# A change to a kernel

A Trainium2 kernel in raw Bass. Each change is traced through the code before it is run; then its result is given, and at the end why.

## The inputs

From the reference program:

~~~python
kernel_name = 'mk_prb_d2_jaxref_r8_2739e7'
~~~

The reference program's inputs, by name, type and shape:

~~~text
L0_attn_hidden_states: float32 [4, 512, 256]
L0_attn_w_qkv: float32 [768, 256]
L0_attn_b_qkv: float32 [768]
L0_attn_w_out: float32 [256, 256]
L0_attn_b_out: float32 [256]
L0_ffn_gate_weight: float32 [16, 256]
L0_ffn_w_gate: float32 [16, 256, 176]
L0_ffn_w_up: float32 [16, 256, 176]
L0_ffn_w_down: float32 [16, 176, 256]
L0_ffn_ws_gate: float32 [256, 352]
L0_ffn_ws_up: float32 [256, 352]
L0_ffn_ws_down: float32 [352, 256]
L1_attn_w_qkv: float32 [384, 256]
L1_attn_b_qkv: float32 [384]
L1_attn_w_out: float32 [256, 256]
L1_attn_b_out: float32 [256]
L1_ffn_W1: float32 [7, 256, 256]
L1_ffn_Wg: float32 [7, 256, 256]
L1_ffn_W2: float32 [7, 256, 256]
L1_ffn_Ws1: float32 [256, 256]
L1_ffn_Wsg: float32 [256, 256]
L1_ffn_Ws2: float32 [256, 256]
L1_ffn_gate_w: float32 [256, 7]
L1_ffn_gate_b: float32 [7]
L1_ffn_biases: float32 [7]
~~~

## The kernel

This version passes the check below. Parts that the changes do not touch are left out, as marked.

~~~python
import concourse.bass as bass
from concourse import mybir
from contextlib import ExitStack
P = 128
B, S, H = 4, 512, 256
T = B * S
TT = T // P
KH = H // P
QT = S // P
E0, TOP0, F0, FS0 = 16, 4, 176, 352
E1, TOP1, F1 = 7, 3, 256
NE, TOP, F = (E0, E1), (TOP0, TOP1), (F0, F1)
NPAIR = tuple(-(-(T * k // P + e - 1) // 2) for e, k in zip(NE, TOP))
PAD = 4 * P
ROWS = tuple(-(-2 * n * P // PAD) * PAD for n in NPAIR)
HX = H + 2
WD = 2 * KH * P + H
# ... lines 18 to 20 left out
WE1 = KH * 2 * WD
NCH1 = (E1 + 1) * KH
# ... lines 23 to 26 left out
AW1 = KH * (H + 2 * NG * HD) + KH * H + KH * (E1 + 1)
NJ = T // P
CF0 = P + 1 + E0 * E0 + E1 * E1 + R
# ... lines 30 to 32 left out
BF = 6 + 3 + 2 * E1 + 2 * H
def program(nc, x_in, aw0_in, aw1_in, ws0_in, moe0_in, moe1_in, pad_in, const_in, bias_in, out):
# ... lines 35 to 37 left out
    with ctx:
# ... lines 39 to 43 left out
        SM, M = 4096, 6688
# ... lines 45 to 70 left out
        def areas(l, cols):
            e, k = NE[l], TOP[l]
            shapes = {"r8": [TT, 8], "m8": [TT, 8], "i8": [TT, 8], "fi": [TT, k], "oh": [TT, k, e], "mask": [TT, e],
                      "tmp": [TT, k, e], "scan0": [25, e], "scan1": [25, e], "base": [TT, e], "cmpb": [2 * NPAIR[l] * e]}
# ... lines 75 to 81 left out
        wexp = [place("wexp0", M, [P, E0 * WE0], f32r), place("wexp1", M, [P, E1 * WE1], f32r)]
        ws_raw = place("ws_raw", M, [P, NFS0, WD])
        w_shared = [[place(f"wsh0_{f}", work0 + 2 * WD * f, [P, 2, WD], f32r) for f in range(NFS0)],
                    [place(f"wsh1_{f}", c, [P, 2, WD], f32r) for f, c in enumerate((xt1 + 8192, on1 + 4104))]]
        stage0 = place("stage0", stg0, [P, 3, WR0])
        stage1 = place("stage1", M + 34912, [P, 4, WD])
# ... lines 88 to 110 left out
        before, ones = const[:, CF0:CF0 + P], const[:, CF0 + P:CF0 + 2 * P]
# ... lines 112 to 118 left out
        gate_b, route_b = bias[:, 9:9 + E1], bias[:, 9 + E1:9 + 2 * E1]
        bo = [bias[:, BF - (2 - i) * H:BF - (1 - i) * H] for i in range(2)]
# ... lines 121 to 142 left out
        (w1_hi, w1_lo), _ = attention_weights(1, AW1, H + 2 * NG * HD, E1 + 1)
# ... lines 144 to 170 left out
        s_dve, s_xb, s_ve, s_rt = sem("s_dve"), sem("s_xb"), sem("s_ve"), sem("s_rt")
        s_xn, s_xnT, s_xh, s_xl = sem("s_xn"), sem("s_xnT"), sem("s_xh"), sem("s_xl")
# ... lines 173 to 176 left out
        a_cx, a_ch, a_cl, a_o, a_y = (sem(n) for n in ("a_cx", "a_ch", "a_cl", "a_o", "a_y"))
        f_gu, f_s, f_h, f_hi, f_lo, f_dn, f_y = (sem(n) for n in ("f_gu", "f_s", "f_h", "f_hi", "f_lo", "f_dn", "f_y"))
# ... lines 179 to 183 left out
        m_raw, m_whi, m_wlo, m_ps = [sem(f"m_raw{i}") for i in range(4)], sem("m_whi"), sem("m_wlo"), sem("m_ps")
# ... lines 185 to 189 left out
        def pairs(l, n):
            return n + l * NPAIR[0]
        def pairs_by_two(l, step, n):
            return step * (n + l * (NPAIR[0] // 2))
# ... lines 194 to 202 left out
            return 2 * (n + l * TOP0)
        def sums(l, b):
            return b if l == 0 else B - 1 + b
        b_pj, b_kv, b_hi, b_lo, b_vt, b_va = (sem(n) for n in ("b_pj", "b_kv", "b_hi", "b_lo", "b_vt", "b_va"))
        b_qd, b_kd, b_sn, b_mx = (sem(n) for n in ("b_qd", "b_kd", "b_sn", "b_mx"))
        b_m1, b_m2, b_mt, b_qm, b_st, b_ex = (sem(n) for n in ("b_m1", "b_m2", "b_mt", "b_qm", "b_st", "b_ex"))
        b_km = sem("b_km")
        b_pv, b_ot, b_ox, b_rc, b_on, b_nt = (sem(n) for n in ("b_pv", "b_ot", "b_ox", "b_rc", "b_on", "b_nt"))
        b_nh, b_nl, b_o, b_y = (sem(n) for n in ("b_nh", "b_nl", "b_o", "b_y"))
        xg = [nc.dram_tensor(f"xg{l}", (ROWS[l], HX), f32, kind="Internal").ap() for l in range(2)]
        yk = [nc.dram_tensor(f"yk{l}", (TOP[l] * T + PAD, H), f32, kind="Internal").ap() for l in range(2)]
        block = ctx.enter_context(nc.Block())
        SPLIT_A0, SPLIT_A1 = 1, 3
        BY_DVE = (5, 6, 7, 8, 10, 12, 14, 15)
        def low_ready(engine, e):
            if e in BY_DVE:
# ... lines 219 to 224 stand in the diff
            return ((0, 2), (3, 0), (6, 7), (4, 5))[b][k] if layer == 1 else 2 * b + k
        def routes(b, s):
            return isinstance(b, int) and b == 0 and s == NG
        def turns(s, following):
            never = QT * R
            if s == NG + 1:
                return {"maxima": 1, "project": never, "values": 4, "outputs": 14}
            if following and NG - 3 <= s < NG:
                return {"maxima": 1, "project": 13, "values": never, "outputs": 11}
            return {"maxima": 1, "project": never, "values": never, "outputs": 14}
        @block.sync
        def _(sp):
            for b in range(B):
                sp.dma_start(x[:, b * QT:(b + 1) * QT, :],
                             x_in[b * S:(b + 1) * S, :].rearrange("(p t) h -> p t h", t=QT)).then_inc(s_x[b], 16)
            sp.dma_start(const[:], const_in).then_inc(s_c, 16)
# ... lines 241 to 244 left out
            for l in range(2):
                n = ROWS[l] // PAD
                sp.dma_start(xg[l].rearrange("(n p) h -> n p h", p=PAD),
                             pad_in[l * PAD:(l + 1) * PAD, :].unsqueeze(0).broadcast_to([n, PAD, HX])).then_inc(m_init, 16)
# ... lines 249 to 269 left out
            for j in range(2, NPAIR[0]):
                load_pair(0, j)
                for e in more.get(j, ()):
# ... lines 273 to 279 left out
            for i in range(2):
                sp.wait_ge(m_st[i], pairs_by_two(0, 32, NPAIR[0] // 2))
# ... lines 282 to 304 left out
                    sp.wait_ge(b_qm, u - 1)
                else:
                    sp.wait_ge(b_km, u + 1)
                sp.dma_start(qs[u % 2][0:24 * R, :].bitcast(f32),
                             qc[g % 4 * 32:g % 4 * 32 + 32, g // 4].bitcast(f32)).then_inc(b_qd, 16)
            for u in range(B * NG):
                stack_keys(u)
                stack_queries(u)
            def load_weights(n):
                if n >= 4:
                    sp.wait_ge(m_wlo, n - 3)
                sp.dma_start(stage1[:, n % 4, :], moe1_in[n * P:(n + 1) * P, :]).then_inc(m_raw[n % 4], 16)
            for n in range(4):
                load_weights(n)
            sp.wait_ge(m_scat, scattered(1, 16 * TT * TOP1))
# ... lines 320 to 330 stand in the diff
                sp.wait_ge(m_st[i], pairs_by_two(1, 32, len(range(i, NPAIR[1], 2))))
            for b in range(B):
                for k in range(TOP1):
                    load_results(1, b, k)
            for b in range(B):
                sp.wait_ge(f_y, batches(1, b + 1))
                sp.wait_ge(m_fin, b + 1)
                sp.dma_start(out[b * S:(b + 1) * S, :].rearrange("(p t) h -> p t h", t=QT),
                             x[:, b * QT:(b + 1) * QT, :]).then_inc(s_out, 16)
            sp.wait_ge(s_out, 16 * B)
        @block.gpsimd
        def _(pool):
            nc.gpsimd.memset(zero[:, 0:1], 0.0).then_inc(s_zero, 1)
            nc.gpsimd.memset(zero[:, 1:2], -0.5).then_inc(s_zero, 1)
            pool.wait_ge(s_zero, 2)
            def high(o, i):
                return nc.gpsimd.tensor_tensor(o, i, zero[:, 0:1].broadcast_to([P, i.shape[1]]), ALU.add)
            def root(layer, b):
                pool.wait_ge(s_ve, layer * B + b + 1)
                nc.gpsimd.tensor_tensor(rs[:, 2, b * QT:(b + 1) * QT], rs[:, 0, b * QT:(b + 1) * QT],
# ... lines 351 to 360 stand in the diff
                    pool.wait_ge(m_slot, layers(l, 1))
                    pool.wait_ge(m_init, 2 * 16)
                    pool.wait_ge(s_xn, (l + 1) * TT)
                if t == 0:
                    if k:
                        pool.wait_ge(m_scat, scattered(l, 16 * TT * k))
                    def column(n):
                        return xn[l][:, :, H + n:H + n + 1].rearrange("p t o -> p (t o)")
                    nc.gpsimd.tensor_tensor(column(0), token, choice[:, k:k + 1].broadcast_to([P, TT]), ALU.add).then_inc(m_dc, 1)
                    high(column(1), wk[l][:].rearrange("p (t k) -> p t k", k=TOP[l])[:, :, k]).then_inc(m_dc, 1)
                    pool.wait_ge(m_dc, choices(l, k + 1))
                at = t * TOP[l] + k
                nc.gpsimd.indirect_dma_start(xg[l], bass.IndirectOffsetOnAxis(ap=slot[l][:, at:at + 1], axis=0),
                                             xn[l][:, t, :], None).then_inc(m_scat, 16)
            def results(l, j):
                pool.wait_ge(m_ix, pairs(l, j + 1))
                pool.wait_ge(m_y, pairs(l, j + 1))
                for i in range(2):
                    nc.gpsimd.indirect_dma_start(yk[l], bass.IndirectOffsetOnAxis(ap=dest[:, j % 8, i:i + 1], axis=0),
                                                 yb[l][:, j % 2, i, :], None).then_inc(m_st[j % 2], 16)
            def low_expert(e):
                w, r = expert0(e), stage0[:, e % 3, :]
                pool.wait_ge(w_hi, e + 1)
                down = slice(WR0 - H, WR0)
                nc.gpsimd.tensor_tensor(w[:, down], r[:, down], w[:, down].bitcast(f32), ALU.subtract)
                nc.gpsimd.tensor_tensor(w[:, WR0:WE0], r[:, 0:WE0 - WR0], w[:, 0:WE0 - WR0].bitcast(f32),
                                        ALU.subtract).then_inc(w_pool, 1)
            def add_results(b):
                pool.wait_ge(m_yg[b], 16 * (TOP0 + TOP1))
                nc.gpsimd.tensor_tensor(yg[1][b][:, 1], yg[1][b][:, 1], yg[1][b][:, 2], ALU.add).then_inc(m_ps, 1)
            for f in range(NFS0):
                pool.wait_ge(m_wsh, f + 1)
# ... lines 393 to 399 stand in the diff
                    low_expert(early[n])
                dispatch(0, n)
            low_expert(9)
            low_expert(11)
            more = {0: (13,)}
            for j in range(NPAIR[0]):
# ... lines 406 to 440 stand in the diff
        def _(pe):
            def mm3(o, w_hi, w_lo, x_hi, x_lo, first, last):
                nc.tensor.matmul(o, w_hi, x_hi, start=first, stop=False)
                nc.tensor.matmul(o, w_hi, x_lo, start=False, stop=False)
                return nc.tensor.matmul(o, w_lo, x_hi, start=False, stop=last)
            def tokens_t(layer, b):
                pe.wait_ge(s_xn, layer * TT + (b + 1) * QT)
                for k in range(KH):
                    for t in range(QT):
                        ins = nc.tensor.transpose(psum[:, xt_bank(layer, b, k), t * P:(t + 1) * P],
                                                  xn[layer][:, b * QT + t, k * P:(k + 1) * P], ident)
                    ins.then_inc(s_xnT, 1)
            def logits(layer, b, o):
                gate_hi, gate_lo = (w0_hi[2], w0_lo[2]) if layer == 0 else (w1_hi[2], w1_lo[2])
                tok = slice(b * S, (b + 1) * S)
                for k in range(KH):
                    ins = mm3(o, gate_hi[k], gate_lo[k], xt_hi[layer][:, k, tok], xt_lo[layer][:, k, tok], k == 0, k == KH - 1)
                ins.then_inc(s_lg, 1)
            def logits_by_token(layer):
                pe.wait_ge(s_lt, (layer + 1) * B)
                for b in range(B):
                    for t in range(QT):
                        ins = nc.tensor.transpose(psum[:, 4 + b, t * P:(t + 1) * P], lt[layer][:, b, t * P:(t + 1) * P],
                                                  ident)
                ins.then_inc(s_lx, 1)
            def to_tokens(bank, y_hi, y_lo, w_hi, w_lo, first, last):
                for t in range(QT):
                    tok = slice(t * P, (t + 1) * P)
                    ins = mm3(psum[:, bank + t // 2, (t % 2) * H:(t % 2 + 1) * H], y_hi[:, tok], y_lo[:, tok],
                              w_hi, w_lo, first and t % 2 == 0, last and t % 2 == 1)
# ... lines 471 to 476 left out
            def shared_up(l, j, nf):
# ... lines 478 to 481 left out
                for c in range(2):
                    for i in range(KH):
                        col = slice((c * KH + i) * P, (c * KH + i + 1) * P)
                        ins = mm3(psum[:, 2 * c + j % 2, :], w_shared[l][f][:, 0, col], w_shared[l][f][:, 1, col],
                                  xt_hi[l][:, i, tok], xt_lo[l][:, i, tok], i == 0, i == KH - 1)
                ins.then_inc(f_gu, 1)
            def shared_down(l, j, nf):
# ... lines 489 to 492 left out
                to_tokens(6, hs_hi[l][:, j % 4, :], hs_lo[l][:, j % 4, :], w_shared[l][f][:, 0, WC:WD], w_shared[l][f][:, 1, WC:WD],
# ... lines 494 to 503 left out
            def pair_up(l, j, off):
# ... lines 505 to 508 left out
                for i in range(2):
                    o = psum[:, 2 * (j % 2) + i, 0:width]
                    for c in range(KH):
                        at = (c * width, WR0 + c * width) if l == 0 else (2 * c * WD, (2 * c + 1) * WD)
                        hi, lo = (wexp[l][:, bass.ds(off[i] + a, width)] for a in at)
# ... lines 514 to 526 left out
            def pair_down(l, j, off):
# ... lines 528 to 530 left out
                for i in range(2):
                    o = psum[:, 6, i * H:(i + 1) * H]
                    hi, lo = ([q[l][:, j % 2, i * KH + c, :] for c in range(KH)] for q in (hbh, hbl))
                    if l == 0:
                        w = [wexp[0][:, bass.ds(off[i] + a, H)] for a in (WR0 - 2 * H, WE0 - H, WR0 - H)]
# ... lines 536 to 540 left out
                    else:
                        for c in range(KH):
                            w = [wexp[1][:, bass.ds(off[i] + ((2 * c + q) * WD + 2 * F1), H)] for q in range(2)]
# ... lines 544 to 547 left out
            def experts_ready(l, j):
                for e in (2 * j, 2 * j + 1):
                    if e < NE[l]:
                        if l == 0:
                            low_ready(pe, e)
                        else:
                            pe.wait_ge(m_wlo, KH * (e + 1))
            def routed(l, banks_free):
                offs = {}
                for j in range(NPAIR[l] + 2):
                    if j == 0:
                        banks_free(4)
                        pair_t(l, 0)
                    if j + 1 < NPAIR[l]:
                        pair_t(l, j + 1)
                    if j < NPAIR[l]:
                        offs[j] = [pe.value_load(eid[0:1, 2 * j + i:2 * j + i + 1], min_val=0,
                                                 max_val=(NE[l] - 1) * (WE0, WE1)[l]) for i in range(2)]
                        experts_ready(l, j)
                        if j < 2:
                            banks_free(2 * j)
                        pair_up(l, j, offs[j])
                    if 0 <= j - 1 < NPAIR[l]:
                        hidden_t(l, j - 1)
                    if j >= 2:
                        if j == 2:
                            banks_free(6)
                        pair_down(l, j - 2, offs[j - 2])
# ... lines 576 to 591 left out
            def attention0(b, last):
                pe.wait_ge(a_lo, b * 4 + 4)
                for t in range(QT):
                    if t == 2:
                        pe.wait_ge(a_y, b + 1)
# ... lines 597 to 602 left out
                if not last:
                    project0(0, 4, b + 1, 4)
                for t in range(QT):
                    pe.wait_ge(a_p, b * QT + (t + 1))
                    if not last:
# ... lines 608 to 611 left out
                if not last:
# ... lines 613 to 619 left out
                if not last:
# ... lines 621 to 653 left out
            def after_attention0(bank):
                if bank == 2:
                    pe.wait_ge(a_y, B + 1)
            routed(0, after_attention0)
            pe.wait_ge(m_y, pairs(0, NPAIR[0]))
# ... lines 659 to 705 left out
            def stage(b, s, last, early={}):
                front, back = not (last and s == NG), s >= 1
                following = not last and s >= 1
                turn = turns(s, following)
                for i in range(QT * R):
# ... lines 711 to 718 left out
                    if i == turn["maxima"] and back:
                        if s == 2:
                            pe.wait_ge(b_on, b * NG + 1)
                        if not last and s in (NG - 2, NG - 1, NG):
# ... lines 723 to 751 left out
            def sequence(b, last):
                for s in range(2, NG + (1 if last else 2)):
                    stage(b, s, last)
                if last:
# ... lines 756 to 806 left out
            def after_outputs(bank):
                pe.wait_ge(b_y, bank // 2 + 1)
            routed(1, after_outputs)
            pe.wait_ge(m_wlo, NCH1)
            pe.wait_ge(m_h, pairs(1, NPAIR[1]))
            shared_up(1, 0, NFS1)
            shared_up(1, 1, NFS1)
            pe.wait_ge(m_y, pairs(1, NPAIR[1]))
# ... lines 815 to 819 left out
        def _(act):
            def copy(o, i):
                return nc.scalar.copy(o, i)
            def high_parts(layer, b):
                for k in range(KH):
                    act.wait_ge(s_xnT, layer * 2 * B + b * KH + k + 1)
                    copy(xt_hi[layer][:, k, b * S:(b + 1) * S], psum[:, xt_bank(layer, b, k), :]).then_inc(s_xh, 1)
            def normalised(layer, b):
                act.wait_ge(s_nm, layer * B + b + 1)
                for t in range(b * QT, (b + 1) * QT):
                    nc.scalar.activation(xn[layer][:, t, 0:H], x[:, t, :], ACT.Identity, scale=rs[:, 4, t:t + 1],
                                         bias=rs[:, 7, t:t + 1]).then_inc(s_xn, 1)
            def logits(layer, b, o):
                act.wait_ge(s_lg, layer * B + b + 1)
                copy(lt[layer][:, b, :], o).then_inc(s_lt, 1)
# ... lines 835 to 843 left out
            def high_expert(e):
                w, r = expert0(e), stage0[:, e % 3, :]
                act.wait_ge(w_raw[e % 3], 16 * (e // 3 + 1))
                copy(w[:, 0:WR0 - H], r[:, 0:WR0 - H])
                nc.scalar.activation(w[:, WR0 - H:WR0], r[:, WR0 - H:WR0], ACT.Identity, scale=upper).then_inc(w_hi, 1)
# ... lines 849 to 873 left out
            def routed(l, weights):
                pair_high(l, 0)
                for j in range(NPAIR[l] + 2):
                    if j + 1 < NPAIR[l]:
                        pair_high(l, j + 1)
                    if j < NPAIR[l]:
                        pair_silu(l, j)
                    if 0 <= j - 1 < NPAIR[l]:
                        hidden_high(l, j - 1)
                    if j >= 2:
                        pair_out(l, j - 2)
                    weights(j)
# ... lines 886 to 904 left out
            def attention0(b, last):
# ... lines 906 to 909 left out
                if not last:
                    projections(b + 1, 4)
                else:
                    high_expert(7)
# ... lines 914 to 916 left out
                if not last:
# ... lines 918 to 921 left out
                if not last:
# ... lines 923 to 925 left out
            for f in range(NFS0):
                copy(w_shared[0][f][:, 0, :], ws_raw[:, f, :]).then_inc(m_wsh, 1)
            for b in range(B):
                logits(0, b, psum[:, 2 * b, :])
            gating_exp(E0, 1, TT)
            shared(0, NFS0)
            act.wait_ge(s_c, 32)
            projections(0, 0)
            values_projected(0, 4)
            values_by_key0(0)
            act.wait_ge(m_wsl, NFS0)
            high_expert(0)
            for b in range(B - 1):
                attention0(b, False)
                if b < 2:
                    high_expert(2 * b + 1)
                    high_expert(2 * b + 2)
            act.wait_ge(a_pj, 6 * B)
            high_expert(5)
# ... lines 945 to 957 stand in the diff
            routed(0, more_experts)
            act.wait_ge(s_split, SPLIT_A1)
            for i in range(2):
                act.wait_ge(m_st[i], pairs_by_two(0, 32, NPAIR[0] // 2))
            for b in range(B):
                for k in (2, 3):
                    r = k * T + b * S
                    act.dma_start(yg[0][b][:, k], yk[0][r:r + S, :].rearrange("(p t) h -> p t h", t=QT)).then_inc(m_yg[b], 16)
            for n in range(2):
                copy(qs[n], zero[:, 0:1].broadcast_to([P, S])).then_inc(b_km, 1)
            for n in range(4):
                copy(km[n], max_rows.unsqueeze(2).broadcast_to([P, R, S])).then_inc(b_km, 1)
            def compact(n, b1, o, at):
                act.wait_ge(b_pj, b1 * 3 + (at + 1))
                if not (isinstance(b1, int) and b1 == 0):
# ... lines 973 to 990 left out
            def stage(b, s, last):
                back, following = s >= 1, not last and s >= 1
                if s >= 2:
                    outputs(b, s - 2)
                for t in range(QT):
                    if isinstance(b, int) and (b, s, t) == (0, 2, 1):
                        gating_exp(E1, 2, TT)
# ... lines 998 to 1007 left out
                if last and s == NG:
# ... lines 1009 to 1025 left out
            for b in range(1, B - 1):
                for s in range(2, NG + 2):
                    stage(b, s, False)
            for s in range(2, NG + 1):
                stage(B - 1, s, True)
            def weights_high(n):
                act.wait_ge(m_raw[n % 4], 16 * (n // 4 + 1))
                if n >= 10:
                    act.wait_ge(b_o, B)
                if n < E1 * KH:
                    o = wexp[1][:, n * 2 * WD:n * 2 * WD + WD]
                else:
                    o = w_shared[1][n - E1 * KH][:, 0, :]
                copy(o, stage1[:, n % 4, :]).then_inc(m_whi, 1)
            act.wait_ge(m_scat, scattered(1, 16 * TT * TOP1))
            for n in range(2 * B):
# ... lines 1042 to 1051 stand in the diff
            shared(1, NFS1)
        @block.vector
        def _(dve):
            v = nc.vector
            done = [0]
            def then(ins):
                done[0] += 1
                ins.then_inc(s_dve, 1)
                dve.wait_ge(s_dve, done[0])
            def moments(layer, b):
                for t in range(b * QT, (b + 1) * QT):
                    ins = v.bn_stats(st[:, t, :], x[:, t, :])
                then(ins)
                for t in range(b * QT, (b + 1) * QT):
                    ins = v.bn_aggr(mv[:, t, :], st[:, t, :])
                then(ins)
                tiles = slice(b * QT, (b + 1) * QT)
                v.tensor_scalar(rs[:, 0, tiles], mv[:, tiles, 1], EPS, None, ALU.add).then_inc(s_ve, 1)
            def root(layer, b):
                tiles = slice(b * QT, (b + 1) * QT)
                ve, r0, t1, rstd = (rs[:, i, tiles] for i in (0, 2, 3, 4))
                dve.wait_ge(s_rt, layer * B + b + 1)
                then(v.tensor_tensor(t1, r0, r0, ALU.mult))
                then(v.tensor_tensor(t1, t1, ve, ALU.mult))
                then(v.tensor_scalar(t1, t1, -0.5, 1.5, ALU.mult, ALU.add))
# ... lines 1077 to 1079 left out
            def low_parts(layer, b):
                for k in range(KH):
                    dve.wait_ge(s_xh, layer * 2 * B + b * KH + k + 1)
                    tok = slice(b * S, (b + 1) * S)
                    v.tensor_tensor(xt_lo[layer][:, k, tok], psum[:, xt_bank(layer, b, k), :], xt_hi[layer][:, k, tok].bitcast(f32),
                                    ALU.subtract).then_inc(s_xl, 1)
            def take_logits(layer, ne):
                dve.wait_ge(s_lx, layer + 1)
                logits = psum[:, 4:8, :].rearrange("p b (t e) -> p (b t) e", e=P)[:, :, 0:ne]
                if layer == 0:
                    v.tensor_copy(lg[:, :, 0:ne], logits).then_inc(s_lc, 1)
                else:
                    v.tensor_tensor(lg[:, :, 0:ne], logits, gate_b.unsqueeze(1).broadcast_to([P, TT, ne]),
                                    ALU.add).then_inc(s_lc, 1)
                dve.wait_ge(s_lc, layer + 1)
            def add_to_tokens(tiles, bank):
                return v.tensor_tensor(x[:, tiles, :], x[:, tiles, :],
                                       psum[:, bank:bank + 2, :].rearrange("p c (t h) -> p (c t) h", h=H), ALU.add)
# ... lines 1098 to 1103 left out
            def exponents(l):
                e = NE[l]
                then(v.reduce_max(mx1, lg[:, :, 0:e], AX.X))
                v.tensor_tensor(pr[:, :, 0:e], lg[:, :, 0:e], mx1.unsqueeze(2).broadcast_to([P, TT, e]),
                                ALU.subtract).then_inc(s_ex, 1)
            def mask_steps(l):
# ... lines 1110 to 1121 left out
                note(v.tensor_tensor(p, p, mx1.unsqueeze(2).broadcast_to([P, TT, e]), ALU.mult))
                yield
                noted()
                if l == 1:
                    note(v.tensor_tensor(r8[:, :, 0:e], p, route_b.unsqueeze(1).broadcast_to([P, TT, e]), ALU.add))
# ... lines 1127 to 1139 left out
                note(v.tensor_tensor(oh[:].rearrange("p t k e -> p (t k) e"),
                                     fi[:].rearrange("p t k -> p (t k)").unsqueeze(2).broadcast_to([P, TT * k, e]),
                                     numbers[:, 0:e].unsqueeze(1).broadcast_to([P, TT * k, e]), ALU.is_equal))
# ... lines 1143 to 1155 left out
            def slot_steps(l):
                e, k, q, nb = NE[l], TOP[l], rt[l], 2 * NPAIR[l]
# ... lines 1158 to 1162 left out
                for n, d in enumerate((1, 2, 4, 8)):
                    a, c = scan[n % 2], scan[(n + 1) % 2]
                    note(v.tensor_tensor(c[:, 8:25, :], a[:, 8:25, :], a[:, 8 - d:25 - d, :], ALU.add))
# ... lines 1166 to 1168 left out
                note(v.tensor_tensor(cb, cnt.unsqueeze(2).broadcast_to([P, e, NJ]),
                                     fills.unsqueeze(1).broadcast_to([P, e, NJ]), ALU.is_gt))
# ... lines 1171 to 1176 left out
                note(v.tensor_tensor(ce, low[l].rearrange("p (a b) -> p a b", b=e),
                                     nblk.unsqueeze(1).broadcast_to([P, e, e]), ALU.mult))
# ... lines 1179 to 1183 left out
                note(v.tensor_tensor(base[:], base[:], scan[0][:, 8:24, :], ALU.add))
                yield
                noted()
                note(v.scalar_tensor_tensor(out=base[:], in0=first_block.unsqueeze(1).broadcast_to([P, TT, e]),
                                            scalar=float(P), in1=base[:], op0=ALU.mult, op1=ALU.add))
                yield
                noted()
                note(v.tensor_tensor(tmp[:], oh[:], base[:].unsqueeze(2).broadcast_to([P, TT, k, e]), ALU.mult))
# ... lines 1192 to 1198 left out
                note(v.tensor_tensor(tmp[:], oh[:], p.unsqueeze(2).broadcast_to([P, TT, k, e]), ALU.mult))
# ... lines 1200 to 1205 left out
                if l == 1:
# ... lines 1207 to 1212 left out
                    note(v.tensor_tensor(weight, weight, sm1.unsqueeze(2).broadcast_to([P, TT, k]), ALU.mult))
# ... lines 1214 to 1216 left out
                note(v.tensor_tensor(at, blocks[0:1, 0:nb].unsqueeze(2).broadcast_to([1, nb, e]),
                                     first_block[0:1].unsqueeze(1).broadcast_to([1, nb, e]), ALU.is_ge))
# ... lines 1219 to 1223 left out
                v.tensor_scalar(eid[0:1, 0:nb], small[0:1, 0:nb], -1.0, float((WE0, WE1)[l]),
                                ALU.add, ALU.mult).then_inc(m_slot, 1)
                dve.wait_ge(m_slot, layers(l, 1))
                yield
            def shared(l, nf, between):
# ... lines 1229 to 1232 left out
                for j in range(B * nf):
# ... lines 1234 to 1239 left out
                    v.tensor_tensor(hs_lo[l][:, j % 4, :], hhs[l][:, j % 2, :], hs_hi[l][:, j % 4, :].bitcast(f32),
                                    ALU.subtract).then_inc(f_lo, 1)
# ... lines 1242 to 1249 left out
            def pair_low(l, j):
                dve.wait_ge(m_xh, pairs(l, j + 1))
                v.tensor_tensor(xbl[l][:, j % 2].rearrange("p c t -> p (c t)"), psum[:, 4, :],
                                xbh[l][:, j % 2].rearrange("p c t -> p (c t)").bitcast(f32), ALU.subtract).then_inc(m_xl, 1)
# ... lines 1254 to 1260 left out
                v.tensor_tensor(hb[l][:, :, 0:F[l]], sgb[l][:, :, 0:F[l]], g[:, :, F[l]:2 * F[l]], ALU.mult).then_inc(m_h, 1)
            def hidden_low(l, j):
                dve.wait_ge(m_hh, pairs(l, j + 1))
                v.tensor_tensor(hbl[l][:, j % 2].rearrange("p c t -> p (c t)"), psum[:, 5, :],
                                hbh[l][:, j % 2].rearrange("p c t -> p (c t)").bitcast(f32), ALU.subtract).then_inc(m_hl, 1)
            def routed(l, weights):
                pair_index(l, 0)
                pair_low(l, 0)
                for j in range(NPAIR[l] + 1):
                    if j + 1 < NPAIR[l]:
                        pair_index(l, j + 1)
                        pair_low(l, j + 1)
                    if j < NPAIR[l]:
                        pair_hidden(l, j)
                    if j >= 1:
                        hidden_low(l, j - 1)
# ... lines 1277 to 1282 stand in the diff
                    noted()
                    note(v.tensor_tensor(x[:, tiles, :], x[:, tiles, :], yg[0][b][:, k], ALU.add))
                if b:
                    dve.wait_ge(m_ps, sums(0, b))
                    noted()
                    note(add_to_tokens(tiles, bank))
                noted()
            def combine1(b):
                dve.wait_ge(f_y, batches(1, b + 1))
                dve.wait_ge(m_ps, sums(1, b + 1))
                for k in range(2):
                    noted()
                    note(v.tensor_tensor(x[:, b * QT:(b + 1) * QT, :], x[:, b * QT:(b + 1) * QT, :], yg[1][b][:, k], ALU.add))
                    if k == 0:
                        yield
                noted()
            def projections(b1, o0):
                for n in range(4):
                    dve.wait_ge(a_hi, b1 * 4 + (n + 1))
                    v.scalar_tensor_tensor(out=qk_lo[:, n, :], in0=psum[:, o0 + n, :], scalar=bq0[:, n:n + 1],
                                           in1=qk_hi[:, n, :].bitcast(f32), op0=ALU.add, op1=ALU.subtract).then_inc(a_lo, 1)
            for b in range(B):
                dve.wait_ge(s_x[b], 16)
                moments(0, b)
                if b >= 1:
                    root(0, b - 1)
            low_parts(0, 0)
            root(0, B - 1)
            low_parts(0, 1)
            dve.wait_ge(s_wh, 1)
            v.tensor_tensor(awr[0][:, AW0:2 * AW0], raw0[:], awr[0][:, 0:AW0].bitcast(f32),
                            ALU.subtract).then_inc(s_split, 1)
            low_parts(0, 2)
            low_parts(0, B - 1)
            take_logits(0, E0)
            exponents(0)
            to_mask, to_slots = mask_steps(0), slot_steps(0)
            def routing0(j, half):
                if j < 6:
                    for _ in range(4):
                        next(to_mask, None)
                if j == 7 and half == 0:
                    place_totals(0, 4)
# ... lines 1326 to 1332 stand in the diff
            dve.wait_ge(f_y, batches(0, B))
            dve.wait_ge(s_c, 32)
            projections(0, 0)
            def values_by_key0(b1):
                for c in range(2):
                    dve.wait_ge(a_vh, b1 * 2 + (c + 1))
                    v.tensor_tensor(v_lo[:, 2 * c:2 * c + 2, :], psum[:, 6 + c, :].rearrange("p (t h) -> p t h", h=H),
                                    v_hi[:, 2 * c:2 * c + 2, :].bitcast(f32), ALU.subtract).then_inc(a_vl, 1)
            def attention0(b, last):
                for t in range(QT):
                    dve.wait_ge(a_sc, b * QT + (t + 1))
                    v.reduce_max(sm[:, 0, t:t + 1], psum[:, t, :], AX.X).then_inc(a_m, 1)
                    dve.wait_ge(a_m, b * QT + (t + 1))
                    v.tensor_scalar(sm[:, 1, t:t + 1], sm[:, 0, t:t + 1], -1.0 / 16.0, None, ALU.mult).then_inc(a_n, 1)
                for t in range(QT):
                    dve.wait_ge(a_e, b * QT + (t + 1))
# ... lines 1349 to 1356 stand in the diff
                    dve.wait_ge(a_ph, b * QT + (t + 1))
                    q = slice(t * P, (t + 1) * P)
# ... lines 1359 to 1364 stand in the diff
                    dve.wait_ge(a_ch, b * 2 + (c + 1))
                    v.tensor_tensor(c_lo[:, c, :], psum[:, c, :], c_hi[:, c, :].bitcast(f32), ALU.subtract).then_inc(a_cl, 1)
                if not last:
                    values_by_key0(b + 1)
                dve.wait_ge(a_o, b + 1)
                add_to_tokens(bass.ts(b, QT), 2).then_inc(a_y, 1)
            v.memset(sm[:, 3, 0:1], 0.0).then_inc(a_y, 1)
            values_by_key0(0)
            def low_expert(e):
                w, r = expert0(e), stage0[:, e % 3, :]
                dve.wait_ge(w_hi, e + 1)
                down = slice(WR0 - H, WR0)
                v.tensor_tensor(w[:, down], r[:, down], w[:, down].bitcast(f32), ALU.subtract)
                v.tensor_tensor(w[:, WR0:WE0], r[:, 0:WE0 - WR0], w[:, 0:WE0 - WR0].bitcast(f32),
                                ALU.subtract).then_inc(w_dve, 1)
# ... lines 1380 to 1391 stand in the diff
            combine0(0, 0)
            moments(1, 0)
            root(1, 0)
            combine0(1, 4)
            low_parts(1, 0)
            moments(1, 1)
            root(1, 1)
            def clear():
                then(v.memset(va[:], 0.0))
                v.memset(va[:, :, :, HD:HD + 1], 1.0)
                then(v.memset(mz[:].bitcast(mybir.dt.uint32), 0))
            NP = NG * QT * R
            def compact(n, b1, o, at):
                dve.wait_ge(b_hi, b1 * 3 + (at + 1))
                if n < 2:
                    v.scalar_tensor_tensor(out=qc[:, n, 2, :], in0=o, scalar=bq1[:, n:n + 1],
                                           in1=qc[:, n, 0, :].bitcast(f32), op0=ALU.add, op1=ALU.subtract).then_inc(b_lo, 1)
                else:
                    v.tensor_tensor(kc[:, 1, :], kv[:], kc[:, 0, :].bitcast(f32), ALU.subtract).then_inc(b_lo, 1)
# ... lines 1411 to 1414 left out
            def normalise(b, g):
                dve.wait_ge(b_ox, b * NG + (g + 1))
                o = psum[:, 0, :].rearrange("p (q c) -> p q c", c=32)
                v.reciprocal(rec[:].unsqueeze(2), o[:, :, HD:HD + 1]).then_inc(b_rc, 1)
                dve.wait_ge(b_rc, b * NG + (g + 1))
                v.tensor_tensor(on[:, bass.ts(b, QT), g * 32:(g + 1) * 32].rearrange("p t (r d) -> p t r d", d=HD),
                                o[:, :, 0:HD].rearrange("p (t r) d -> p t r d", r=R),
                                rec[:].rearrange("p (t r) -> p t r", r=R).unsqueeze(3).broadcast_to([P, QT, R, HD]),
                                ALU.mult).then_inc(b_on, 1)
            def stage(b, s, last, early={}):
                front, following = not (last and s == NG), not last and s >= 1
                turn = turns(s, following)
                first = isinstance(b, int) and b == 0
                for i in range(QT * R):
# ... lines 1429 to 1436 left out
                    if i == turn["maxima"] + 1 and s >= 1:
                        dve.wait_ge(b_mt, b * NG + s)
                        v.tensor_tensor(qm[(s - 1) % 2], psum[:, 0, :], qs[(s - 1) % 2].bitcast(f32),
                                        ALU.add).then_inc(b_qm, 1)
# ... lines 1441 to 1447 left out
                if front:
# ... lines 1449 to 1455 left out
                    v.scalar_tensor_tensor(out=z[:, :, :, 1], in0=m, scalar=-1.0, in1=z[:, :, :, 0].bitcast(f32),
                                           op0=ALU.mult, op1=ALU.subtract).then_inc(b_m2, 1)
# ... lines 1458 to 1469 left out
            take_logits(1, E1)
            exponents(1)
            for s in range(1, NG + 2):
                stage(0, s, False)
            for _ in to_slots1:
                pass
                pass
            for b in range(1, B - 1):
                for s in range(2, NG + 2):
                    stage(b, s, False)
            for s in range(2, NG + 1):
                stage(B - 1, s, True)
            normalise(B - 1, NG - 1)
            dve.wait_ge(m_scat, scattered(1, 16 * TT * TOP1))
            for n in range(2 * B):
                dve.wait_ge(b_nh, n + 1)
# ... lines 1486 to 1497 stand in the diff
                        yield
                    v.memset(rs[:, 7, b:b + 1], 0.0).then_inc(m_fin, 1)
                    yield
            to_tokens = all_results()
            def add_results(j, half):
                if j >= 3 and j % 2:
                    next(to_tokens, None)
            shared(1, NFS1, add_results)
            for _ in to_tokens:
                pass
def kernel(**inputs):
    import numpy as np
    import concourse.bacc as bacc
    from concourse.bass_utils import run_bass_kernel_spmd
    a = {k: np.ascontiguousarray(v) for k, v in inputs.items()}
# ... lines 1513 to 1540 left out
    experts1 = np.concatenate([a["L1_ffn_W1"], a["L1_ffn_Wg"], a["L1_ffn_W2"]], 2).reshape(E1 * KH * P, WD)
# ... lines 1542 to 1558 left out
    for e in range(E1):
        const[:, P + 1 + E0 * E0 + e * E1:P + 1 + E0 * E0 + e * E1 + e] = 1.0
    bias = np.concatenate([columns(a["L0_attn_b_qkv"]), columns(a["L1_attn_b_qkv"]),
                           np.broadcast_to(a["L1_ffn_gate_b"], (P, E1)),
                           np.broadcast_to(a["L1_ffn_biases"], (P, E1)),
                           np.broadcast_to(a["L0_attn_b_out"], (P, H)),
                           np.broadcast_to(a["L1_attn_b_out"], (P, H))], 1)
# ... lines 1566 to 1575 left out
    return r.results[0]["out_0"].reshape(B, S, H)
~~~

## The check

Each version is built for the chip and then run in the instruction-level simulator with its race detector on. The run must end, and the outputs must be finite and agree with the reference within bounds. A version can fail by a data race, a semaphore race, a deadlock, NaN or inf, wrong values, a read of memory that it has not written, or a refusal by the build. The simulator fills memory that was never written with NaN and refuses most reads of bytes that still belong to an earlier tile. The race detector takes semaphore waits and drains, with what follows from them, as order. Queue order serves between TensorE's matmuls and transposes, except in the row-tile case below; on another engine it does not order a compute instruction's write after an earlier compute instruction's read, whatever the distance. It also counts as data races, when nothing orders them, two engines on one PSUM bank and 32-partition quadrant, reads included; two matmuls from different row tiles of one tiling mode into one bank and quadrant; and two Pool instructions in which different Q7 cores both read or both write the same 16 partitions, the cores being counted from each operand's start partition. A wait on an engine's compute instruction covers its earlier compute instructions. Most reads of SBUF or PSUM bytes last written under another tensor's name are refused, padding included.

## Change 1, to the kernel above

~~~diff
--- before.py
+++ after.py
@@ -219,6 +219,11 @@
                 engine.wait_ge(w_dve, BY_DVE.index(e) + 1)
             else:
                 engine.wait_ge(w_pool, sum(n not in BY_DVE for n in range(e + 1)))
+        def chunk(n):
+            if n < E1 * KH:
+                w = wexp[1][:, n * 2 * WD:(n + 1) * 2 * WD]
+                return w[:, 0:WD], w[:, WD:2 * WD]
+            return w_shared[1][n - E1 * KH][:, 0, :], w_shared[1][n - E1 * KH][:, 1, :]
         def expert0(e):
             return wexp[0][:, e * WE0:(e + 1) * WE0]
         def xt_bank(layer, b, k):
@@ -320,11 +325,11 @@
             sp.wait_ge(b_nt, 2 * B)
             load_pair(1, 0)
             load_pair(1, 1)
-            for n in range(4, 10):
+            for n in range(4, 12):
                 load_weights(n)
             for j in range(2, NPAIR[1]):
                 load_pair(1, j)
-                for n in (2 * j + 6, 2 * j + 7):
+                for n in (2 * j + 8, 2 * j + 9):
                     if n < NCH1:
                         load_weights(n)
             for i in range(2):
@@ -351,10 +356,8 @@
                                         zero[:, 1:2].broadcast_to([P, QT]), ALU.pow).then_inc(s_rt, 1)
             for b in range(B):
                 root(0, b)
-            def add_bias(layer):
-                pool.wait_ge(s_xn, (layer + 1) * TT)
-                nc.gpsimd.tensor_tensor(x[:], x[:], bo[layer].unsqueeze(1).broadcast_to([P, TT, H]),
-                                        ALU.add).then_inc(s_xb, 1)
+            def add_bias(layer, t):
+                nc.gpsimd.tensor_tensor(x[:, t, :], x[:, t, :], bo[layer], ALU.add).then_inc(s_xb, 1)
             def dispatch(l, n):
                 k, t = n // TT, n % TT
                 if n == 0:
@@ -393,7 +396,6 @@
                 nc.gpsimd.tensor_tensor(w_shared[0][f][:, 1, :], ws_raw[:, f, :], w_shared[0][f][:, 0, :].bitcast(f32),
                                         ALU.subtract).then_inc(m_wsl, 1)
             pool.wait_ge(s_c, 32)
-            add_bias(0)
             early = {0: 0, 20: 1, 24: 2, 44: 3, 48: 4}
             for n in range(TT * TOP0):
                 if n in early:
@@ -406,35 +408,30 @@
                 results(0, j)
                 for e in more.get(j, ()):
                     low_expert(e)
-                if j == 16:
+                if j == 2:
+                    pool.wait_ge(a_y, B + 1)
+                if 2 <= j < 2 + TT:
+                    add_bias(0, j - 2)
+                if j == 18:
                     for i, c in enumerate((slice(0, AWA), slice(AWA, AW1))):
                         pool.wait_ge(s_wh, 2 + i)
                         nc.gpsimd.tensor_tensor(awr[1][:, AW1 + c.start:AW1 + c.stop], raw1[i][:],
                                                 awr[1][:, c].bitcast(f32), ALU.subtract).then_inc(s_split, 1)
             for b in range(B):
                 root(1, b)
-            def chunk(n):
-                if n < E1 * KH:
-                    w = wexp[1][:, n * 2 * WD:(n + 1) * 2 * WD]
-                    return w[:, 0:WD], w[:, WD:2 * WD]
-                return w_shared[1][n - E1 * KH][:, 0, :], w_shared[1][n - E1 * KH][:, 1, :]
             for b in range(B):
                 for g in range(NG):
                     pool.wait_ge(b_mt, b * NG + g + 1)
-                    if b == 0 and g == 1:
-                        add_bias(1)
                     u = b * NG + g - 12
                     if 0 <= u < TT:
                         for i in range(TOP1):
                             dispatch(1, u * TOP1 + i)
-            for n in range(NCH1):
-                w_high, w_low = chunk(n)
-                pool.wait_ge(m_whi, n + 1)
-                nc.gpsimd.tensor_tensor(w_low, stage1[:, n % 4, :], w_high.bitcast(f32), ALU.subtract).then_inc(m_wlo, 1)
-                if n >= 12:
-                    results(1, n - 12)
-            for j in range(NCH1 - 12, NPAIR[1]):
+            for j in range(NPAIR[1]):
                 results(1, j)
+                if j == 2:
+                    pool.wait_ge(b_y, B)
+                if 2 <= j < 2 + TT:
+                    add_bias(1, j - 2)
             for b in range(B):
                 add_results(b)
         @block.tensor
@@ -945,13 +942,11 @@
             high_expert(6)
             attention0(B - 1, True)
             act.wait_ge(a_o, B)
-            high_expert(8)
             act.wait_ge(m_scat, scattered(0, 16 * TT * TOP0))
-            high_expert(9)
             def more_experts(j):
-                for e in {0: (10, 11), 1: (12, 13), 2: (14,), 3: (15,)}.get(j, ()):
+                for e in {0: (8, 9), 1: (10, 11), 2: (12, 13), 3: (14,), 4: (15,)}.get(j, ()):
                     high_expert(e)
-                if j == 18:
+                if j == 20:
                     act.wait_ge(s_raw, 3 * 16)
                     for i, c in enumerate((slice(0, AWA), slice(AWA, AW1))):
                         copy(awr[1][:, c], raw1[i][:]).then_inc(s_wh, 1)
@@ -1042,10 +1037,10 @@
                 act.wait_ge(b_nt, n + 1)
                 b, k = n // KH, n % KH
                 copy(on_hi[:, k, b * S:(b + 1) * S], psum[:, n, :]).then_inc(b_nh, 1)
-            for n in range(8):
+            for n in range(10):
                 weights_high(n)
             def more_weights(j):
-                for n in (2 * j + 8, 2 * j + 9):
+                for n in (2 * j + 10, 2 * j + 11):
                     if n < NCH1:
                         weights_high(n)
             routed(1, more_weights)
@@ -1277,6 +1272,7 @@
                     weights(j)
             def combine0(b, bank):
                 dve.wait_ge(f_y, batches(0, b + 1))
+                dve.wait_ge(s_xb, TT)
                 dve.wait_ge(m_yg[b], 16 * TOP0)
                 tiles = slice(b * QT, (b + 1) * QT)
                 for k in range(1 if b else TOP0):
@@ -1326,7 +1322,6 @@
                 if j >= 7:
                     for _ in range(3):
                         next(to_slots, None)
-            dve.wait_ge(s_xb, 1)
             shared(0, NFS0, routing0)
             for _ in to_slots:
                 pass
@@ -1349,8 +1344,6 @@
                     v.reciprocal(sm[:, 3, t:t + 1], sm[:, 2, t:t + 1]).then_inc(a_r, 1)
                     dve.wait_ge(a_r, b * QT + (t + 1))
                     v.tensor_scalar(prob[:, t, :], prob[:, t, :], sm[:, 3, t:t + 1], None, ALU.mult).then_inc(a_p, 1)
-                if last:
-                    low_expert(5)
                 if not last:
                     projections(b + 1, 4)
                 for t in range(QT):
@@ -1359,6 +1352,7 @@
                     v.tensor_tensor(p_lo[:, :, q], psum[:, 4 + t, :].rearrange("p (c q) -> p c q", q=P),
                                     p_hi[:, :, q].bitcast(f32), ALU.subtract).then_inc(a_pl, 1)
                 if last:
+                    low_expert(5)
                     low_expert(6)
                     low_expert(7)
                 for c in range(KH):
@@ -1380,12 +1374,11 @@
             for b in range(B - 1):
                 attention0(b, False)
             attention0(B - 1, True)
-            low_expert(8)
             dve.wait_ge(m_scat, scattered(0, 16 * TT * TOP0))
             v.memset(hb[0][:], 0.0).then_inc(m_pad, 1)
             dve.wait_ge(m_pad, 1)
             def more_experts(j):
-                for e in {0: (10,), 1: (12,), 2: (14,), 3: (15,)}.get(j, ()):
+                for e in {0: (8,), 1: (10,), 2: (12,), 3: (14,), 4: (15,)}.get(j, ()):
                     low_expert(e)
             routed(0, more_experts)
             dve.wait_ge(a_y, B + 1)
@@ -1486,12 +1479,24 @@
                 b, k = n // KH, n % KH
                 v.tensor_tensor(on_lo[:, k, b * S:(b + 1) * S], psum[:, n, :], on_hi[:, k, b * S:(b + 1) * S].bitcast(f32),
                                 ALU.subtract).then_inc(b_nl, 1)
-            dve.wait_ge(s_xb, 2)
-            for b in range(B):
+            def low_chunk(n):
+                w_high, w_low = chunk(n)
+                dve.wait_ge(m_whi, n + 1)
+                v.tensor_tensor(w_low, stage1[:, n % 4, :], w_high.bitcast(f32), ALU.subtract).then_inc(m_wlo, 1)
+            for b in range(B):
+                low_chunk(2 * b)
+                low_chunk(2 * b + 1)
                 dve.wait_ge(b_o, b + 1)
                 add_to_tokens(slice(b * QT, (b + 1) * QT), 2 * b).then_inc(b_y, 1)
             dve.wait_ge(b_y, B)
-            routed(1, lambda j: None)
+            low_chunk(8)
+            low_chunk(9)
+            def more_weights(j):
+                for n in (2 * j + 10, 2 * j + 11):
+                    if n < NCH1:
+                        low_chunk(n)
+            routed(1, more_weights)
+            dve.wait_ge(s_xb, 2 * TT)
             def all_results():
                 for b in range(B):
                     for _ in combine1(b):
~~~

### Trace

1. Hunks in order.
- H1: `chunk` moves to shared scope, unchanged.
- H2: SP loads layer-1 weight chunks 4..11 before the pair loop, then (2j+8, 2j+9); touches `stage1`, `m_raw`, `m_wlo`.
- H3: `add_bias` becomes per tile, without its `s_xn` wait; `s_xb` +1 per tile.
- H4: the early `add_bias(0)` is removed.
- H5: Pool adds the bias on `x` inside both result loops, after `a_y` or `b_y`; the `awr[1]` split moves from j=16 to j=18; Pool's low-chunk loop (`m_whi`, `m_wlo`) is removed.
- H6: ACT `high_expert(8)` and `(9)` move into `more_experts(0)`; the schedule shifts by one; the `awr[1]` copy moves to j=20.
- H7: ACT does ten `weights_high` first, then (2j+10, 2j+11).
- H8: `combine0` waits `s_xb >= TT`.
- H9: DVE's `s_xb >= 1` wait is removed.
- H10, H11: `low_expert(5)` moves later in the last `attention0`.
- H12: DVE `low_expert(8)` moves into `more_experts(0)`.
- H13: DVE takes over the low chunks (`low_chunk`); final wait `s_xb >= 2*TT`.

2. Constants. T=2048, TT=16, QT=4. NPAIR[0] = ceil((64+15)/2) = 40. NPAIR[1] = ceil((48+6)/2) = 27. NCH1 = 16, and the routed experts use chunks 0..13.

3. Layer-0 experts on TensorE. In `routed`, `experts_ready(0, j)` waits for experts 2j and 2j+1, so experts 8 and 9 are needed at j=4, before `pair_up(0,4)`. The operand of `pair_up` is `wexp[l][:, bass.ds(off[i] + a, width)]`, with a loaded offset. Block number n belongs to an expert numbered at most n if every earlier expert owns at least one block. That depends on the routing lines, partly left out and unchanged, and the waits themselves are unchanged.

4. Can H6 and H12 deadlock through Pool? Pool runs `low_expert(9)` and `low_expert(11)` before its loop `results(0, j)`. These wait `w_hi >= 10` and `w_hi >= 12`.
- ACT now raises `w_hi` to 10 at the end of its j=0 and to 12 at the end of its j=1.
- ACT j=0 runs `pair_high(0,0)`, `pair_high(0,1)`, `pair_silu(0,0)`; j=1 runs `pair_high(0,2)`, `pair_silu(0,1)`, `hidden_high(0,0)`.
- None of them is `pair_out`, which starts at j=2 and fills `yb`, drained by Pool's `results`.
- `high_expert(e)` waits on `w_raw[e % 3]`, fed by SP. `stage0` has three slots, so expert 11 follows the low of 8 (DVE, end of j=0), and expert 10 follows the low of 7.
- SP's order of expert loads against `load_pair` is in lines 249 to 279, left out. The printed loop issues `load_pair(0, j)` before `more.get(j)` for j from 2.
- Before the change ACT did 10 and 11 at j=0 and 12 and 13 at j=1; each now comes one trip later.
- If SP loaded expert 12 (after the low of 9) and 13 (after the low of 10, DVE end of j=1) at j=2, `load_pair(0,3)` follows them. DVE's j=1 needs pair 2 only, already loaded, and ACT's `high_expert(10)` at j=1 likewise needs pair 2.
- Expert 11 needs the low of 8, which needs DVE j=0, hence pairs 0 and 1. ACT j=1 needs pair 2 before `high_expert(10)`. A cycle arises only if SP waits for the low of 10 or 11 before loading pair 2; those lines are unseen, and the printed ones show no cycle.

5. Pool j=0 then runs `low_expert(13)`, waiting `w_hi >= 14`, which is ACT's end of j=2. ACT j=2 contains `pair_out(0,0)`; `results(0,0)` precedes `low_expert(13)` on Pool, and pair 0 needs no earlier store. ACT j=3 `pair_out(0,1)` uses the other `yb` slot. No circle closes here.

6. The `awr[1]` split. Pool at j=18 waits `s_wh >= 2`, after `results(0,18)`. ACT copies at the end of its j=20, after `pair_out(0,18)`, which at most needs the store of pair 16. Pool has issued it already. The distance of two trips resolves.

7. Layer-0 bias against readers and writers of `x`.
- DVE increments `a_y` once by memset and once per `add_to_tokens` in `attention0`; `a_y >= 5` is the last attention add. A wait on it covers DVE's earlier instructions: `moments(0, b)` and the shared-expert adds.
- ACT's `normalised(0, b)` reads `x`. Pool waited `s_xn >= 16` in `dispatch(0, 0)`, earlier in its stream, so the dropped wait is replaced.
- Next DVE access: `combine0` waits `s_xb >= 16`, raised by j=2..17, exactly 16 increments from one engine. `moments(1, 0)` follows `combine0(0, 0)`; later calls follow in DVE's stream.
- `bo[layer]` is [P, H] in SBUF, matching `x[:, t, :]`. Pool waited `s_c >= 32` before.
- The sum `x + bias + attention + experts` is only reordered.

8. Consecutive Pool instructions. The Trainium skill, "GPSIMD Engine Reference", warns that program order does not order the Q7 cores. Each `add_bias` has all operands starting at partition 0 and writes a different tile, so every core stays on its own 16 partitions.

9. Layer-1 bias.
- `b_y >= 4` is DVE's last attention `add_to_tokens`, covering `moments(1, b)` and all `combine0`.
- `dispatch(1, 0)` waited `s_xn >= 32` at u=0; u = b*NG+g-12 reaches 15 as before.
- j=2..17 lies below 27, so `s_xb` reaches 32. DVE waits for 32 before `all_results` and `shared(1, ...)`, the next writers of `x`.
- Pool's `results(1, j)` up to 17 depend on DVE's `routed(1)`, which precedes that wait: no cycle.

10. Weight ring, layer 1. `load_weights(n)` waits `m_wlo >= n-3`, that is low chunk n-4, which read slot n%4 after `m_whi >= n-3`. `m_wlo` now comes from DVE only, in order 0..15.
- ACT: chunks 0..9 first; chunk 9 needs low 5 (DVE b=2), which follows `b_o >= 2`. TensorE's output projection needs `b_nl`, finished before the low chunks, and ACT's `b_nh` copies precede `weights_high`.
- DVE b=3 needs highs 6 and 7, loaded after lows 2 and 3. Lows 8 and 9 follow.
- SP loads 10 and 11 after lows 6 and 7, then `load_pair(1,2)`, then 12 and 13 after lows 8 and 9; j=3 loads 14 and 15 after lows 10 and 11 (DVE end of j=0, ACT end of j=0, pairs 0 and 1 only). j=4 gives 16, skipped.
- TensorE j=2 needs `m_wlo >= 12`; j=3 needs expert 6, `m_wlo >= 14`, DVE end of j=1. DVE j=1 needs `pair_t(1,2)` and `pair_up(1,1)`, both earlier. Chunks 14 and 15 come at j=2.
- `m_raw[n % 4]` has one transfer in flight per slot.

11. Do the destinations alias live buffers? ACT's first ten chunks follow the `m_scat` wait; before, chunks 8 and 9 came later, at j=0, without a `b_o` wait in `weights_high`, whose guard `n >= 10` is kept. They now precede `pair_high(1,0)`, which followed TensorE's `banks_free(4)`, `b_y >= 3`. Order remains through loads: chunk 8 follows low 4, after DVE's `b_o >= 2`; chunk 9 follows low 5, the same. Pool's lows earlier carried no such order. Whether chunks 8 and 9 overlap `on_hi`/`on_lo` of batches 2 and 3 depends on placements left out; the guard places the overlap from chunk 10. DVE's lows follow `m_whi`, inheriting ACT's waits.

12. DVE neighbours. `low_chunk` writes f32r SBUF from SBUF inputs at partition 0, the form of `low_expert`. Its neighbours touch `x` and PSUM, other bytes. `low_expert(5)` later delays SP's load of expert 8 only; ACT needs it at j=0.

13. Weighing. No printed line gives a certain fault. The riskiest new access is Pool's write of `x[:, t, :]`, closed by `pool.wait_ge(a_y, B + 1)`, `pool.wait_ge(b_y, B)` and the two `s_xb` waits. Open possibilities are a cycle in SP's unseen expert loads and aliasing of chunks 8 and 9. The forecast is a pass.

Verdict before the run: it passes the check (chance of passing: 66 in 100).

### Result

The version passed the check. It also gave the right result on a Trainium2 chip.

## Why change 1 passed

A near version failed with a data race:

~~~text
RaceCondition: Single-core race (core 0)
READ(x_49) without proper synchronization with prior op WRITE(x_49) which is Pool instruction #265, but this READ is only synchronized with Pool instructions through #242.
Prior Instruction I-1575 :  PL TensorTensor wait:S[b_y]>=4 out=[dt.float32@x_49_set:[[4096, 128], [1, 256]]] in=[dt.float32@x_49_set:[[4096, 128], [1, 256]], dt.float32@bias_51_set+279:[[535, 128], [1, 256]]] op=AluOpType.add  update:S[s_xb]++1
[cut]
~~~

From that version to this one:

~~~diff
--- before.py
+++ after.py
@@ -1286,5 +1286,4 @@
             def combine1(b):
                 dve.wait_ge(f_y, batches(1, b + 1))
-                dve.wait_ge(s_xb, 2 * TT)
                 dve.wait_ge(m_ps, sums(1, b + 1))
                 for k in range(2):
@@ -1498,4 +1497,5 @@
                         low_chunk(n)
             routed(1, more_weights)
+            dve.wait_ge(s_xb, 2 * TT)
             def all_results():
                 for b in range(B):
~~~

The weakest place was Pool's late write of `x[:, t, :]` in `add_bias(1, j - 2)`. The deciding rule is the check's own: two engines' accesses to the same bytes, at least one of them a write, need a semaphore wait, or what follows from one, to order them. `pool.wait_ge(b_y, B)` puts the bias after DVE's attention adds. `dve.wait_ge(s_xb, 2 * TT)`, standing before `shared(1, NFS1, add_results)`, puts every later DVE access after all 32 bias adds.

The near version had that wait inside `combine1`, behind the `f_y` wait. `add_results` first advances that generator at j=3, so `shared(1, ...)` started with no wait for layer 1's increments of `s_xb`; DVE had waited only for `TT`, in `combine0`.

The message's writer, I-1575, waits `b_y>=4`, writes the first 256 columns of `x`, and reads `bias` at 279 with row length 535. BF = 6+3+14+512 = 535 and `bo[1]` starts at 535-256 = 279, so it is `add_bias(1, 0)`. The reader is cut from the message; it is likely DVE's shared-expert add into batch 0's tiles, in left-out lines of `shared`. That read knew Pool only through #242, short of #265.

In layer 0 the wait inside `combine0` suffices, because `shared(0, NFS0, routing0)` precedes DVE's attention adds, which `pool.wait_ge(a_y, B + 1)` covers.

The trace in hindsight. Step 9 decided it: the wait for 32 stands before both `all_results` and `shared(1, ...)`. That `shared` touches `x` rested on left-out lines; the near version's race supports it.

Step 12 is false in "Its neighbours touch `x` and PSUM": `low_chunk(0)` follows the write of `on_lo`, and the calls inside `routed` follow `pair_hidden` or `hidden_low`, which write `hb` and `hbl`.

Steps 3, 4 and 11, and step 12's "expert 8 only", rested on left-out lines. Step 4 is also too narrow in "A cycle arises only if": a wait of SP for the low of 8 before loading pair 1 would close one too, since DVE's j=0 needs pair 1. The pass settles, for this check, the doubts about a cycle in SP's expert loads and about aliasing of chunks 8 and 9.

To carry over. When an in-place add on a shared buffer moves later on another engine, check that the consumer's wait stands before that engine's first access in emitted order, including accesses in a loop that only calls the waiting helper after some trips.
